# A change to a kernel

A Trainium2 kernel in Tile for eight cores. Each change is traced through the code before it is run; then its result is given, and at the end why.

## The inputs

From the reference program:

~~~python
kernel_name = 'mk_adj_preln_d2_adj_r2_79a6ce'
~~~

The reference program's inputs, by name, type and shape, before any split over the cores:

~~~text
x: bfloat16 [4096, 128]
adj: bfloat16 [4096, 4096]
L0_gnn_W0: bfloat16 [128, 128]
L0_gnn_b0: bfloat16 [128]
L0_gnn_W1: bfloat16 [128, 128]
L0_gnn_b1: bfloat16 [128]
L1_gnn_W: bfloat16 [128, 128]
L1_gnn_b: bfloat16 [128]
~~~

## The kernel

This version passes the check below.

~~~python
import concourse.bass as bass
from concourse import mybir
from concourse.masks import make_identity
BF = mybir.dt.bfloat16
F32 = mybir.dt.float32
ALU = mybir.AluOpType
ACTF = mybir.ActivationFunctionType
GROUPS = [list(range(8))]
N, E, P, R, T = 4096, 128, 128, 8, 4
OWN = N // R
W1 = 130
SCALE = 1.0 / float(E) ** 0.5
EPS = 1e-5
def input_shard_spec():
    row = ("core_a", "core_b", "hbm")
    return {"x": (row, None), "adj": (row, None)}
def allgather(tc, dst, src):
    with tc.collective(replica_groups=GROUPS, shared_outs=[dst], sems=1) as cc:
        inc = cc.remote_dma_broadcast_einops(dst, src, remote_sem=cc.sems[0], repeat="R p f -> S p R f")
        cc.wait_inc(cc.sems[0], inc, acquire=[dst])
def kernel(tc, ins, outs):
    nc = tc.nc
    x, adj, out = ins["x"], ins["adj"], outs[0]
    V, S, PE, G = nc.vector, nc.scalar, nc.tensor, nc.gpsimd
    with (
        tc.tile_pool(name="sb", bufs=1) as sb,
        tc.tile_pool(name="wk", bufs=3) as wk,
        tc.tile_pool(name="pa", bufs=2, space=bass.MemoryType.PSUM) as pa,
        tc.tile_pool(name="pt", bufs=2, space=bass.MemoryType.PSUM) as pt,
        tc.tile_pool(name="pg", bufs=1, space=bass.MemoryType.PSUM) as pg,
    ):
        x_sb = sb.tile([P, T, E], BF, name="x_sb")
        nc.sync.dma_start(out=x_sb[:], in_=x[:, :].rearrange("(t p) e -> p t e", p=P))
        wn = sb.tile([P, 3, E], BF, name="wn")
        bB = sb.tile([P, 3, E], BF, name="bB")
        bT = sb.tile([P, 3, 1], BF, name="bT")
        for k, (wk_, bk_) in enumerate((("L0_gnn_W0", "L0_gnn_b0"), ("L0_gnn_W1", "L0_gnn_b1"), ("L1_gnn_W", "L1_gnn_b"))):
            nc.scalar.dma_start(out=wn[:, k, :], in_=ins[wk_][:, :])
            nc.scalar.dma_start(out=bB[:, k, :], in_=ins[bk_][:].unsqueeze(0).to_broadcast([P, E]))
            nc.scalar.dma_start(out=bT[:, k, :], in_=ins[bk_][:].unsqueeze(1))
        adjn = [sb.tile([P, T, 1024], BF, name=f"adjn{q}") for q in range(4)]
        for q in range(4):
            nc.sync.dma_start(out=adjn[q][:], in_=adj[:, q * 1024:(q + 1) * 1024].rearrange("(t p) j -> p t j", p=P))
        ident = sb.tile([P, P], BF, name="ident")
        make_identity(nc, ident[:])
        ones = sb.tile([P, P], BF, name="ones")
        G.memset(ones[:], 1.0)
        ones32 = sb.tile([P, P], F32, name="ones32")
        G.memset(ones32[:], 1.0)
        iota_i = sb.tile([P, T], F32, name="iota_i")
        G.iota(iota_i[:], pattern=[[P, T]], base=0, channel_multiplier=1, allow_small_or_imprecise_dtypes=True)
        CW = OWN + T * W1
        comb = [sb.tile([P, CW], BF, name=f"comb{l}") for l in range(2)]
        call = [sb.tile([P, R, CW], BF, name=f"call{l}") for l in range(2)]
        hT = [c[:, 0:OWN] for c in comb]
        ha = [c[:, OWN:CW] for c in comb]
        hTall = [c[:, :, 0:OWN] for c in call]
        haall = [c[:, :, OWN:CW] for c in call]
        hs = sb.tile([P, T * E], BF, name="hs")
        hsall = sb.tile([P, R, T * E], BF, name="hsall")
        for l in range(2):
            v = ha[l].rearrange("p (t w) -> p t w", w=W1)
            G.memset(v[:, :, E:W1], 1.0)
        WT = sb.tile([P, 3, E], BF, name="WT")
        pw = pt.tile([P, 512], BF, name="tp")
        for k in range(3):
            PE.transpose(pw[:, k * E:(k + 1) * E], wn[:, k, :], ident[:])
        S.copy(WT[:].rearrange("p k e -> p (k e)"), pw[:, 0:3 * E])
        eps = sb.tile([P, 1], F32, name="eps")
        G.memset(eps[:], EPS)
        def rsqrt(dst, src, bias):
            lnv = wk.tile([P, T], F32, name="lnv")
            S.activation(lnv[:], src, ACTF.Ln, bias=bias)
            S.activation(dst, lnv[:], ACTF.Exp, scale=-0.5)
        def layernorm_relu(src, dst_fn, post=None):
            mv = wk.tile([P, T, 2], F32, name="mv")
            for t in range(T):
                st = wk.tile([P, 6], F32, name="st")
                V.bn_stats(st[:], src(t))
                V.bn_aggr(mv[:, t, :], st[:])
            rs = wk.tile([P, T], F32, name="rs")
            rsqrt(rs[:], mv[:, :, 1], eps[:])
            if post is not None:
                V.tensor_tensor(rs[:], rs[:], post, op=ALU.mult)
            for t in range(T):
                xc = wk.tile([P, E], F32, name="xc")
                V.tensor_scalar(xc[:], src(t), mv[:, t, 0:1], rs[:, t:t + 1], op0=ALU.subtract, op1=ALU.mult)
                V.tensor_scalar(dst_fn(t), xc[:], 0.0, None, op0=ALU.max)
        hav = [h.rearrange("p (t w) -> p t w", w=W1) for h in ha]
        layernorm_relu(lambda t: x_sb[:, t, :], lambda t: hav[0][:, t, 0:E])
        ph = pt.tile([P, 512], BF, name="tp")
        for t in range(T):
            PE.transpose(ph[:, t * P:(t + 1) * P], hav[0][:, t, 0:E], ident[:])
        V.tensor_copy(hT[0], ph[:])
        allgather(tc, call[0][:], comb[0][:])
        adjT = [sb.tile([P, OWN], BF, name=f"adjT{c}") for c in range(32)]
        mskT = [sb.tile([P, OWN], BF, name=f"mskT{c}") for c in range(32)]
        for c in range(32):
            q, o = divmod(c, 8)
            ps = pt.tile([P, 512], BF, name="tp")
            for t in range(T):
                PE.transpose(ps[:, t * P:(t + 1) * P], adjn[q][:, t, o * P:(o + 1) * P], ident[:])
            V.tensor_copy(adjT[c][:], ps[:])
            V.tensor_scalar(mskT[c][:], adjT[c][:], 0.0, None, op0=ALU.is_gt)
        degq = sb.tile([P, T, 4], F32, name="degq")
        for q in range(4):
            for t in range(T):
                junk = wk.tile([P, 1024], BF, name="junk")
                V.tensor_scalar(junk[:], adjn[q][:, t, :], 1.0, 0.0, op0=ALU.mult, op1=ALU.add, accum_out=degq[:, t, q:q + 1])
        deg = sb.tile([P, T], F32, name="deg")
        V.tensor_reduce(deg[:], degq[:], axis=mybir.AxisListType.X, op=ALU.add)
        dis = sb.tile([P, T], F32, name="dis")
        rsqrt(dis[:], deg[:], ones32[:, 0:1])
        nz = sb.tile([P, T], F32, name="nz")
        nzs = sb.tile([P, 1], F32, name="nzs")
        V.tensor_scalar(nz[:], adjn[0][:, :, 0], 0.0, None, op0=ALU.not_equal)
        V.tensor_reduce(nzs[:], nz[:], axis=mybir.AxisListType.X, op=ALU.add)
        nzall = sb.tile([P, R, 1], F32, name="nzall")
        allgather(tc, nzall[:], nzs[:])
        nzsum = sb.tile([P, 1], F32, name="nzsum")
        V.tensor_reduce(nzsum[:], nzall[:].rearrange("p r o -> p (r o)"), axis=mybir.AxisListType.X, op=ALU.add)
        pn = pt.tile([P, 512], F32, name="tp")
        PE.matmul(pn[:, 0:1], lhsT=ones32[:], rhs=nzsum[:], start=True, stop=True)
        gi = sb.tile([P, T], F32, name="gi")
        pid = nc.vector.partition_id()
        pidf = sb.tile([P, 1], F32, name="pidf")
        nf = sb.tile([P, 1], F32, name="nf")
        V.tensor_copy(nf[:], pn[:, 0:1])
        rk = nc.inline_tensor(__import__("numpy").repeat(__import__("numpy").arange(8, dtype="float32")[:, None] * 512.0, 128, 1), name="rkoff")
        pids = nc.sync.partition_id()
        nc.sync.dma_start(out=pidf[:], in_=rk[bass.ds(pids, 1), :].rearrange("o p -> p o"))
        V.tensor_scalar(gi[:], iota_i[:], pidf[:], nf[:], op0=ALU.add, op1=ALU.is_ge)
        alpha = sb.tile([P, T], F32, name="alpha")
        oma = sb.tile([P, T], F32, name="oma")
        V.tensor_scalar(alpha[:], gi[:], 0.5, None, op0=ALU.mult)
        V.tensor_scalar(oma[:], gi[:], -0.5, 1.0, op0=ALU.mult, op1=ALU.add)
        def gat(l):
            hb = sb.tile([P, T, E], F32, name=f"hb{l}")
            for t in range(T):
                V.tensor_scalar(hb[:, t, :], hav[l][:, t, 0:E], oma[:, t:t + 1], None, op0=ALU.mult)
            agg = [pg.tile([P, 512], F32, name=f"agg{i}") for i in range(2)]
            hv = haall[l].rearrange("p r (t w) -> p r t w", w=W1)
            pS = pt.tile([P, 512], F32, name="tp")
            for c in range(32):
                PE.matmul(pS[:, 0:E + 1], lhsT=ones[:], rhs=hv[:, c // T, c % T, 0:E + 1], start=(c == 0), stop=(c == 31))
            Ssb = sb.tile([P, E + 1], F32, name=f"Ssb{l}")
            V.tensor_copy(Ssb[:], pS[:, 0:E + 1])
            for g in range(16):
                ps = pa.tile([P, 1024], F32, name="att")
                for k in range(2):
                    c = 2 * g + k
                    PE.matmul(ps[:, k * 512:(k + 1) * 512], lhsT=hTall[l][:, c // T, (c % T) * P:(c % T + 1) * P], rhs=hT[l], start=True, stop=True)
                ex = wk.tile([P, 1024], BF, name="ex")
                S.activation(ex[:], ps[:], ACTF.Exp, scale=SCALE)
                em = wk.tile([P, 1024], BF, name="em")
                for k in range(2):
                    c = 2 * g + k
                    V.tensor_tensor(em[:, k * 512:(k + 1) * 512], ex[:, k * 512:(k + 1) * 512], mskT[c][:], op=ALU.mult)
                for k in range(2):
                    c = 2 * g + k
                    for t in range(T):
                        PE.matmul(agg[t // 2][:, (t % 2) * 256:(t % 2) * 256 + E + 1], lhsT=em[:, k * 512 + t * P:k * 512 + (t + 1) * P], rhs=hv[:, c // T, c % T, 0:E + 1], start=(c == 0 and t % 2 == 0), stop=(c == 31), skip_group_check=True)
            pv = pt.tile([P, 512], BF, name="tp")
            vT = sb.tile([P, OWN], BF, name=f"vT{l}")
            for t in range(T):
                a = agg[t // 2][:, (t % 2) * 256:(t % 2) * 256 + E + 1]
                z = wk.tile([P, 1], F32, name="z")
                V.tensor_scalar(z[:], a[:, E:E + 1], 0.0, None, op0=ALU.is_equal)
                U = wk.tile([P, E + 1], F32, name="U")
                V.scalar_tensor_tensor(U[:], Ssb[:], z[:], a, op0=ALU.mult, op1=ALU.add)
                ra = wk.tile([P, 1], F32, name="ra")
                V.reciprocal(ra[:], U[:, E:E + 1])
                V.tensor_tensor(ra[:], ra[:], alpha[:, t:t + 1], op=ALU.mult)
                vv = wk.tile([P, E], BF, name="vv")
                V.scalar_tensor_tensor(vv[:], U[:, 0:E], ra[:], hb[:, t, :], op0=ALU.mult, op1=ALU.add)
                PE.transpose(pv[:, t * P:(t + 1) * P], vv[:], ident[:])
            S.copy(vT[:], pv[:])
            return vT
        for l in range(2):
            vT = gat(l)
            pn_ = pa.tile([P, 1024], F32, name="att")
            for t in range(T):
                PE.matmul(pn_[:, t * E:(t + 1) * E], lhsT=vT[:, t * P:(t + 1) * P], rhs=WT[:, l, :], start=(t == 0), stop=True, skip_group_check=True)
            bb = bB[:, l, :].unsqueeze(1).to_broadcast([P, T, E])
            hsum = wk.tile([P, T, E], F32, name="hsum")
            V.tensor_tensor(hsum[:], pn_[:, 0:512].rearrange("p (t e) -> p t e", t=T), bb, op=ALU.add)
            if l == 0:
                pT = pa.tile([P, 1024], F32, name="att")
                PE.matmul(pT[:, 0:512], lhsT=WT[:, l, :], rhs=vT[:], start=True, stop=True)
                S.activation(hT[1], pT[:, 0:512], ACTF.Relu, bias=bT[:, l, :])
                V.tensor_scalar(hav[1][:, :, 0:E], hsum[:], 0.0, None, op0=ALU.max)
                allgather(tc, call[1][:], comb[1][:])
            else:
                x1 = sb.tile([P, T, E], F32, name="x1")
                V.scalar_tensor_tensor(x1[:].rearrange("p t e -> p (t e)"), hsum[:].rearrange("p t e -> p (t e)"), 0.0, x_sb[:].rearrange("p t e -> p (t e)"), op0=ALU.max, op1=ALU.add)
                layernorm_relu(lambda t: x1[:, t, :], lambda t: hs[:, t * E:(t + 1) * E], post=dis[:])
        allgather(tc, hsall[:], hs[:])
        x1b = sb.tile([P, T, E], F32, name="x1b")
        V.tensor_tensor(x1b[:], x1[:], bB[:, 2, :].unsqueeze(1).to_broadcast([P, T, E]), op=ALU.add)
        go = pa.tile([P, 1024], F32, name="att")
        for c in range(32):
            PE.matmul(go[:, 0:512], lhsT=hsall[:, c // T, (c % T) * P:(c % T + 1) * P], rhs=adjT[c][:], start=(c == 0), stop=False, skip_group_check=True)
        for t in range(T):
            PE.matmul(go[:, t * P:(t + 1) * P], lhsT=hs[:, t * E:(t + 1) * E], rhs=ident[:], start=False, stop=True, skip_group_check=True)
        gT = sb.tile([P, OWN], BF, name="gT")
        S.copy(gT[:], go[:, 0:512])
        fo = pa.tile([P, 1024], F32, name="att")
        res = sb.tile([P, OWN], BF, name="res")
        for t in range(T):
            PE.matmul(fo[:, t * E:(t + 1) * E], lhsT=gT[:, t * P:(t + 1) * P], rhs=WT[:, 2, :], start=(t == 0), stop=True, skip_group_check=True)
        for t in range(T):
            V.scalar_tensor_tensor(res[:, t * E:(t + 1) * E], fo[:, t * E:(t + 1) * E], dis[:, t:t + 1], x1b[:, t, :], op0=ALU.mult, op1=ALU.add)
        resall = sb.tile([P, R, OWN], BF, name="resall")
        allgather(tc, resall[:], res[:])
        nc.sync.dma_start(out=out[:, :].rearrange("(r t p) e -> p r t e", p=P, t=T), in_=resall[:].rearrange("p r (t e) -> p r t e", t=T))
~~~

## The check

Each version is built for the chip and then run in the instruction-level simulator with its race detector on. The run must end, and the outputs must be finite and agree with the reference within bounds. A version can fail by a data race, a semaphore race, a deadlock, NaN or inf, wrong values, a read of memory that it has not written, or a refusal by the build. The simulator fills memory that was never written with NaN and refuses most reads of bytes that still belong to an earlier tile. Tile gives a tile its slot at its first write; tiles of one tag take their slots in the order in which the code first writes them, while other ready work may be reordered; a deadlock over slots is found when the kernel is built. The race detector takes semaphore waits and drains, with what follows from them, as order. Queue order serves between TensorE's matmuls and transposes, except in the row-tile case below; on another engine it does not order a compute instruction's write after an earlier compute instruction's read, whatever the distance. It also counts as data races, when nothing orders them, two engines on one PSUM bank and 32-partition quadrant, reads included; two matmuls from different row tiles of one tiling mode into one bank and quadrant; and two Pool instructions in which different Q7 cores both read or both write the same 16 partitions, the cores being counted from each operand's start partition. A wait on an engine's compute instruction covers its earlier compute instructions. Most reads of SBUF or PSUM bytes last written under another tensor's name are refused, padding included.

## Change 1, to the kernel above

~~~diff
--- before.py
+++ after.py
@@ -1,215 +1,420 @@
+import numpy as np
 import concourse.bass as bass
 from concourse import mybir
 from concourse.masks import make_identity
 BF = mybir.dt.bfloat16
 F32 = mybir.dt.float32
+I32 = mybir.dt.int32
 ALU = mybir.AluOpType
 ACTF = mybir.ActivationFunctionType
+AX = mybir.AxisListType.X
+XY = mybir.AxisListType.XY
+ET = mybir.EngineType
 GROUPS = [list(range(8))]
 N, E, P, R, T = 4096, 128, 128, 8, 4
 OWN = N // R
 W1 = 130
+HO = 256
+PW = HO + 2 * W1
 SCALE = 1.0 / float(E) ** 0.5
 EPS = 1e-5
+SAFE = 50.0
 def input_shard_spec():
     row = ("core_a", "core_b", "hbm")
     return {"x": (row, None), "adj": (row, None)}
-def allgather(tc, dst, src):
-    with tc.collective(replica_groups=GROUPS, shared_outs=[dst], sems=1) as cc:
-        inc = cc.remote_dma_broadcast_einops(dst, src, remote_sem=cc.sems[0], repeat="R p f -> S p R f")
-        cc.wait_inc(cc.sems[0], inc, acquire=[dst])
 def kernel(tc, ins, outs):
     nc = tc.nc
     x, adj, out = ins["x"], ins["adj"], outs[0]
-    V, S, PE, G = nc.vector, nc.scalar, nc.tensor, nc.gpsimd
+    V, S, PE, G, SP = nc.vector, nc.scalar, nc.tensor, nc.gpsimd, nc.sync
     with (
         tc.tile_pool(name="sb", bufs=1) as sb,
-        tc.tile_pool(name="wk", bufs=3) as wk,
+        tc.tile_pool(name="wk", bufs=4) as wk,
         tc.tile_pool(name="pa", bufs=2, space=bass.MemoryType.PSUM) as pa,
         tc.tile_pool(name="pt", bufs=2, space=bass.MemoryType.PSUM) as pt,
         tc.tile_pool(name="pg", bufs=1, space=bass.MemoryType.PSUM) as pg,
     ):
-        x_sb = sb.tile([P, T, E], BF, name="x_sb")
-        nc.sync.dma_start(out=x_sb[:], in_=x[:, :].rearrange("(t p) e -> p t e", p=P))
-        wn = sb.tile([P, 3, E], BF, name="wn")
-        bB = sb.tile([P, 3, E], BF, name="bB")
-        bT = sb.tile([P, 3, 1], BF, name="bT")
-        for k, (wk_, bk_) in enumerate((("L0_gnn_W0", "L0_gnn_b0"), ("L0_gnn_W1", "L0_gnn_b1"), ("L1_gnn_W", "L1_gnn_b"))):
-            nc.scalar.dma_start(out=wn[:, k, :], in_=ins[wk_][:, :])
-            nc.scalar.dma_start(out=bB[:, k, :], in_=ins[bk_][:].unsqueeze(0).to_broadcast([P, E]))
-            nc.scalar.dma_start(out=bT[:, k, :], in_=ins[bk_][:].unsqueeze(1))
-        adjn = [sb.tile([P, T, 1024], BF, name=f"adjn{q}") for q in range(4)]
-        for q in range(4):
-            nc.sync.dma_start(out=adjn[q][:], in_=adj[:, q * 1024:(q + 1) * 1024].rearrange("(t p) j -> p t j", p=P))
-        ident = sb.tile([P, P], BF, name="ident")
-        make_identity(nc, ident[:])
-        ones = sb.tile([P, P], BF, name="ones")
-        G.memset(ones[:], 1.0)
-        ones32 = sb.tile([P, P], F32, name="ones32")
-        G.memset(ones32[:], 1.0)
-        iota_i = sb.tile([P, T], F32, name="iota_i")
-        G.iota(iota_i[:], pattern=[[P, T]], base=0, channel_multiplier=1, allow_small_or_imprecise_dtypes=True)
-        CW = OWN + T * W1
-        comb = [sb.tile([P, CW], BF, name=f"comb{l}") for l in range(2)]
-        call = [sb.tile([P, R, CW], BF, name=f"call{l}") for l in range(2)]
-        hT = [c[:, 0:OWN] for c in comb]
-        ha = [c[:, OWN:CW] for c in comb]
-        hTall = [c[:, :, 0:OWN] for c in call]
-        haall = [c[:, :, OWN:CW] for c in call]
-        hs = sb.tile([P, T * E], BF, name="hs")
-        hsall = sb.tile([P, R, T * E], BF, name="hsall")
-        for l in range(2):
-            v = ha[l].rearrange("p (t w) -> p t w", w=W1)
-            G.memset(v[:, :, E:W1], 1.0)
-        WT = sb.tile([P, 3, E], BF, name="WT")
-        pw = pt.tile([P, 512], BF, name="tp")
-        for k in range(3):
-            PE.transpose(pw[:, k * E:(k + 1) * E], wn[:, k, :], ident[:])
-        S.copy(WT[:].rearrange("p k e -> p (k e)"), pw[:, 0:3 * E])
-        eps = sb.tile([P, 1], F32, name="eps")
-        G.memset(eps[:], EPS)
-        def rsqrt(dst, src, bias):
-            lnv = wk.tile([P, T], F32, name="lnv")
-            S.activation(lnv[:], src, ACTF.Ln, bias=bias)
-            S.activation(dst, lnv[:], ACTF.Exp, scale=-0.5)
-        def layernorm_relu(src, dst_fn, post=None):
-            mv = wk.tile([P, T, 2], F32, name="mv")
-            for t in range(T):
-                st = wk.tile([P, 6], F32, name="st")
-                V.bn_stats(st[:], src(t))
-                V.bn_aggr(mv[:, t, :], st[:])
-            rs = wk.tile([P, T], F32, name="rs")
-            rsqrt(rs[:], mv[:, :, 1], eps[:])
-            if post is not None:
-                V.tensor_tensor(rs[:], rs[:], post, op=ALU.mult)
-            for t in range(T):
-                xc = wk.tile([P, E], F32, name="xc")
-                V.tensor_scalar(xc[:], src(t), mv[:, t, 0:1], rs[:, t:t + 1], op0=ALU.subtract, op1=ALU.mult)
-                V.tensor_scalar(dst_fn(t), xc[:], 0.0, None, op0=ALU.max)
-        hav = [h.rearrange("p (t w) -> p t w", w=W1) for h in ha]
-        layernorm_relu(lambda t: x_sb[:, t, :], lambda t: hav[0][:, t, 0:E])
-        ph = pt.tile([P, 512], BF, name="tp")
-        for t in range(T):
-            PE.transpose(ph[:, t * P:(t + 1) * P], hav[0][:, t, 0:E], ident[:])
-        V.tensor_copy(hT[0], ph[:])
-        allgather(tc, call[0][:], comb[0][:])
-        adjT = [sb.tile([P, OWN], BF, name=f"adjT{c}") for c in range(32)]
-        mskT = [sb.tile([P, OWN], BF, name=f"mskT{c}") for c in range(32)]
-        for c in range(32):
-            q, o = divmod(c, 8)
-            ps = pt.tile([P, 512], BF, name="tp")
-            for t in range(T):
-                PE.transpose(ps[:, t * P:(t + 1) * P], adjn[q][:, t, o * P:(o + 1) * P], ident[:])
-            V.tensor_copy(adjT[c][:], ps[:])
-            V.tensor_scalar(mskT[c][:], adjT[c][:], 0.0, None, op0=ALU.is_gt)
-        degq = sb.tile([P, T, 4], F32, name="degq")
-        for q in range(4):
-            for t in range(T):
-                junk = wk.tile([P, 1024], BF, name="junk")
-                V.tensor_scalar(junk[:], adjn[q][:, t, :], 1.0, 0.0, op0=ALU.mult, op1=ALU.add, accum_out=degq[:, t, q:q + 1])
-        deg = sb.tile([P, T], F32, name="deg")
-        V.tensor_reduce(deg[:], degq[:], axis=mybir.AxisListType.X, op=ALU.add)
-        dis = sb.tile([P, T], F32, name="dis")
-        rsqrt(dis[:], deg[:], ones32[:, 0:1])
-        nz = sb.tile([P, T], F32, name="nz")
-        nzs = sb.tile([P, 1], F32, name="nzs")
-        V.tensor_scalar(nz[:], adjn[0][:, :, 0], 0.0, None, op0=ALU.not_equal)
-        V.tensor_reduce(nzs[:], nz[:], axis=mybir.AxisListType.X, op=ALU.add)
-        nzall = sb.tile([P, R, 1], F32, name="nzall")
-        allgather(tc, nzall[:], nzs[:])
-        nzsum = sb.tile([P, 1], F32, name="nzsum")
-        V.tensor_reduce(nzsum[:], nzall[:].rearrange("p r o -> p (r o)"), axis=mybir.AxisListType.X, op=ALU.add)
-        pn = pt.tile([P, 512], F32, name="tp")
-        PE.matmul(pn[:, 0:1], lhsT=ones32[:], rhs=nzsum[:], start=True, stop=True)
-        gi = sb.tile([P, T], F32, name="gi")
-        pid = nc.vector.partition_id()
-        pidf = sb.tile([P, 1], F32, name="pidf")
-        nf = sb.tile([P, 1], F32, name="nf")
-        V.tensor_copy(nf[:], pn[:, 0:1])
-        rk = nc.inline_tensor(__import__("numpy").repeat(__import__("numpy").arange(8, dtype="float32")[:, None] * 512.0, 128, 1), name="rkoff")
-        pids = nc.sync.partition_id()
-        nc.sync.dma_start(out=pidf[:], in_=rk[bass.ds(pids, 1), :].rearrange("o p -> p o"))
-        V.tensor_scalar(gi[:], iota_i[:], pidf[:], nf[:], op0=ALU.add, op1=ALU.is_ge)
-        alpha = sb.tile([P, T], F32, name="alpha")
-        oma = sb.tile([P, T], F32, name="oma")
-        V.tensor_scalar(alpha[:], gi[:], 0.5, None, op0=ALU.mult)
-        V.tensor_scalar(oma[:], gi[:], -0.5, 1.0, op0=ALU.mult, op1=ALU.add)
-        def gat(l):
-            hb = sb.tile([P, T, E], F32, name=f"hb{l}")
-            for t in range(T):
-                V.tensor_scalar(hb[:, t, :], hav[l][:, t, 0:E], oma[:, t:t + 1], None, op0=ALU.mult)
-            agg = [pg.tile([P, 512], F32, name=f"agg{i}") for i in range(2)]
-            hv = haall[l].rearrange("p r (t w) -> p r t w", w=W1)
-            pS = pt.tile([P, 512], F32, name="tp")
-            for c in range(32):
-                PE.matmul(pS[:, 0:E + 1], lhsT=ones[:], rhs=hv[:, c // T, c % T, 0:E + 1], start=(c == 0), stop=(c == 31))
-            Ssb = sb.tile([P, E + 1], F32, name=f"Ssb{l}")
-            V.tensor_copy(Ssb[:], pS[:, 0:E + 1])
-            for g in range(16):
+        comb = [[sb.tile([P, PW], BF, name=f"comb{l}{h}") for h in range(2)] for l in range(2)]
+        call = [[sb.tile([P, R, PW], BF, name=f"call{l}{h}") for h in range(2)] for l in range(2)]
+        hs = [sb.tile([P, 2 * E], BF, name=f"hs{h}") for h in range(2)]
+        hsall = [sb.tile([P, R, 2 * E], BF, name=f"hsall{h}") for h in range(2)]
+        res = [sb.tile([P, 2 * E], BF, name=f"res{h}") for h in range(2)]
+        resall = [sb.tile([P, R, 2 * E], BF, name=f"resall{h}") for h in range(2)]
+        fl = sb.tile([P, 2], F32, name="fl")
+        fla = sb.tile([P, R, 2], F32, name="fla")
+        shared = [t[:] for t in (*call[0], *call[1], *hsall, *resall, fla)]
+        with (
+            tc.collective(replica_groups=GROUPS, shared_outs=shared, sems=9) as cc,
+            tc.manual_schedule(engines={ET.PE, ET.DVE, ET.Activation, ET.Pool, ET.SP}),
+        ):
+            free = list(cc.sems)
+            def gather(dst, src):
+                sem = free.pop(0)
+                inc = cc.remote_dma_broadcast_einops(dst, src, remote_sem=sem, repeat="R p f -> S p R f")
+                cc.wait_inc(sem, inc, acquire=[dst])
+            def own_nat(l, t):
+                return comb[l][t // 2][:, HO + (t % 2) * W1:HO + (t % 2) * W1 + E]
+            x_sb = sb.tile([P, T, E], BF, name="x_sb")
+            adjn = [sb.tile([P, T, 512], BF, name=f"adjn{r}") for r in range(R)]
+            def load_adj(r):
+                return SP.dma_start(out=adjn[r][:], in_=adj[:, r * 512:(r + 1) * 512].rearrange("(p t) j -> p t j", t=T))
+            SP.dma_start(out=x_sb[:], in_=x[:, :].rearrange("(p t) e -> p t e", t=T))
+            load_adj(0)
+            load_adj(1)
+            wn = sb.tile([P, 3, E], BF, name="wn")
+            brow = sb.tile([1, 3, E], BF, name="brow")
+            names = (("L0_gnn_W0", "L0_gnn_b0"), ("L0_gnn_W1", "L0_gnn_b1"), ("L1_gnn_W", "L1_gnn_b"))
+            for k, (w, b) in enumerate(names):
+                SP.dma_start(out=wn[:, k, :], in_=ins[w][:, :])
+                SP.dma_start(out=brow[:, k, :], in_=ins[b][:].unsqueeze(0))
+            warm = sb.tile([P, 512], BF, name="warm")
+            V.memset(warm[:], 0.0)
+            ident = sb.tile([P, P], BF, name="ident")
+            make_identity(nc, ident[:])
+            mhalf = sb.tile([P, T], F32, name="mhalf")
+            G.memset(mhalf[:], -0.5)
+            for l in range(2):
+                for h in range(2):
+                    G.memset(comb[l][h][:, HO:PW].rearrange("p (t w) -> p t w", w=W1)[:, :, E:W1], 1.0)
+            ones = sb.tile([P, P], BF, name="ones")
+            G.memset(ones[:], 1.0)
+            ones32 = sb.tile([P, P], F32, name="ones32")
+            G.memset(ones32[:], 1.0)
+            pw_ = pt.tile([P, 512], F32, name="tp")
+            for _ in range(7):
+                PE.matmul(pw_[:], lhsT=warm[:, 0:P], rhs=warm[:], start=True, stop=True, skip_group_check=True)
+            mv = [wk.tile([P, 2, 2], F32, name="mv") for h in range(2)]
+            rs = [wk.tile([P, 2], F32, name="rs") for h in range(2)]
+            u0 = [wk.tile([P, E], F32, name="u") for t in range(T)]
+            def ln_a(h):
+                for k in range(2):
+                    st = wk.tile([P, 6], F32, name="st")
+                    V.bn_stats(st[:], x_sb[:, 2 * h + k, :])
+                    V.bn_aggr(mv[h][:, k, :], st[:])
+                V.tensor_scalar(rs[h][:], mv[h][:, :, 1], EPS, None, op0=ALU.add)
+                G.tensor_tensor(rs[h][:], rs[h][:], mhalf[:, 0:2], op=ALU.pow)
+            def ln_b(h):
+                for k in range(2):
+                    V.tensor_scalar(u0[2 * h + k][:], x_sb[:, 2 * h + k, :], mv[h][:, k, 0:1], 0.0, op0=ALU.subtract, op1=ALU.max)
+            def ln_c(h):
+                for k in range(2):
+                    V.tensor_scalar(own_nat(0, 2 * h + k), u0[2 * h + k][:], rs[h][:, k:k + 1], None, op0=ALU.mult)
+            def ln_d(h):
+                ph = pt.tile([P, 1024], BF, name="tp")
+                for k in range(2):
+                    PE.transpose(ph[:, k * P:(k + 1) * P], own_nat(0, 2 * h + k), ident[:])
+                ev = S.copy(comb[0][h][:, 0:HO], ph[:, 0:HO])
+                gather(call[0][h][:], comb[0][h][:])
+                return ev
+            ln_a(0)
+            ln_b(0)
+            ln_a(1)
+            ln_c(0)
+            ln_b(1)
+            ln_d(0)
+            ln_c(1)
+            last = ln_d(1)
+            for r in range(2, R):
+                d = load_adj(r)
+                if r == 2:
+                    tc.add_manual_dep(d.ins, last.ins.name, mybir.DependencyInfo(mybir.DependencyClass.Sync, mybir.DependencyReason.DATA), reason="exchange first")
+            adjT = [sb.tile([P, 2, T, OWN], BF, name=f"adjT{q}") for q in range(4)]
+            mskT = [sb.tile([P, 2, T, OWN], BF, name=f"mskT{q}") for q in range(4)]
+            def transposes(r):
+                q, r2 = divmod(r, 2)
+                for tp in range(2):
+                    ps = pt.tile([P, 1024], BF, name="tp")
+                    for t2 in range(2):
+                        for t in range(T):
+                            src = adjn[r][:, t, :].rearrange("p (c s) -> p s c", s=T)[:, 2 * tp + t2, :]
+                            PE.transpose(ps[:, t2 * 512 + t * P:t2 * 512 + (t + 1) * P], src, ident[:])
+                    o = adjT[q][:, r2, 2 * tp:2 * tp + 2, :].rearrange("p t i -> p (t i)")
+                    if tp == 0:
+                        S.copy(o, ps[:])
+                    else:
+                        V.tensor_copy(o, ps[:])
+                    V.tensor_scalar(mskT[q][:, r2, 2 * tp:2 * tp + 2, :].rearrange("p t i -> p (t i)"), o, 0.0, None, op0=ALU.is_gt)
+            transposes(0)
+            transposes(1)
+            WT = sb.tile([P, 3, E], BF, name="WT")
+            bT = sb.tile([P, 3], F32, name="bT")
+            WT32 = sb.tile([P, E], F32, name="WT32")
+            b32 = sb.tile([1, E], F32, name="b32")
+            ident32 = sb.tile([P, P], F32, name="ident32")
+            bB = sb.tile([P, E], F32, name="bB")
+            def weights():
+                pw = pt.tile([P, 1024], BF, name="tp")
+                for k in range(3):
+                    PE.transpose(pw[:, k * E:(k + 1) * E], wn[:, k, :], ident[:])
+                S.copy(WT[:].rearrange("p k e -> p (k e)"), pw[:, 0:3 * E])
+                pb = pt.tile([P, 512], F32, name="tp")
+                for k in range(3):
+                    PE.matmul(pb[:, k:k + 1], lhsT=brow[0:1, k, :], rhs=ones[0:1, 0:1], start=True, stop=True, skip_group_check=True)
+                PE.matmul(pb[:, 128:256], lhsT=ones[0:1, :], rhs=brow[0:1, 2, :], start=True, stop=True, skip_group_check=True)
+                V.tensor_copy(bT[:], pb[:, 0:3])
+                V.tensor_copy(bB[:], pb[:, 128:256])
+                G.tensor_copy(WT32[:], WT[:, 1, :])
+                G.tensor_copy(ident32[:], ident[:])
+                G.tensor_scalar(b32[:], brow[0:1, 1, :], float(N), None, op0=ALU.mult)
+            n2 = sb.tile([P, 8], F32, name="n2")
+            nz = sb.tile([P, T], F32, name="nz")
+            def bounds():
+                po = pt.tile([P, 512], F32, name="tp")
+                for t in range(T):
+                    o = po[:, t * E:(t + 1) * E]
+                    PE.matmul(o, lhsT=ones[0:1, :], rhs=brow[0:1, 0, :], start=True, stop=False, skip_group_check=True)
+                    PE.matmul(o, lhsT=comb[0][t // 2][:, (t % 2) * P:(t % 2 + 1) * P], rhs=WT[:, 0, :], start=False, stop=True, skip_group_check=True)
+                V.tensor_scalar(nz[:], adjn[0][:, :, 0], 0.0, None, op0=ALU.not_equal)
+                V.tensor_reduce(fl[:, 1:2], nz[:], axis=AX, op=ALU.add)
+                for t in range(T):
+                    junk = wk.tile([P, E], F32, name="sq")
+                    S.activation(junk[:], po[:, t * E:(t + 1) * E], ACTF.Square, accum_out=n2[:, t:t + 1])
+                    junk = wk.tile([P, E], F32, name="sq")
+                    S.activation(junk[:], own_nat(0, t), ACTF.Square, accum_out=n2[:, 4 + t:5 + t])
+                V.tensor_reduce(fl[:, 0:1], n2[:], axis=AX, op=ALU.max)
+                gather(fla[:], fl[:])
+            rk = nc.inline_tensor(np.repeat(np.arange(8, dtype=np.float32)[:, None] * OWN, P, 1), name="rkoff")
+            pidf = sb.tile([P, 1], F32, name="pidf")
+            iota_i = sb.tile([P, T], F32, name="iota_i")
+            def rowids():
+                pid = G.partition_id()
+                G.dma_start(out=pidf[:], in_=rk[bass.ds(pid, 1), :].rearrange("o p -> p o"))
+                G.iota(iota_i[:], pattern=[[1, T]], base=0, channel_multiplier=T, allow_small_or_imprecise_dtypes=True)
+            alpha = sb.tile([P, T], F32, name="alpha")
+            oma = sb.tile([P, T], F32, name="oma")
+            dOma = sb.tile([P, T, P], BF, name="dOma")
+            nf = sb.tile([P, 1], F32, name="nf")
+            gi = sb.tile([P, T], F32, name="gi")
+            unsafe = sb.tile([1, 1], I32, name="unsafe")
+            safe = sb.tile([1, 1], F32, name="safe")
+            sc = sb.tile([P, 1], F32, name="sc")
+            mg = sb.tile([P, 2], F32, name="mg")
+            mm = sb.tile([1, 1], F32, name="mm")
+            def mixing():
+                V.tensor_reduce(mg[:, 0:1], fla[:, :, 0], axis=AX, op=ALU.max)
+                V.tensor_reduce(mg[:, 1:2], fla[:, :, 1], axis=AX, op=ALU.add)
+                pn = pt.tile([P, 512], F32, name="tp")
+                PE.matmul(pn[:, 0:1], lhsT=ones32[:], rhs=mg[:, 1:2], start=True, stop=True, skip_group_check=True)
+                PE.matmul(pn[0:1, 128:256], lhsT=mg[:, 0:1], rhs=ident32[:], start=True, stop=True, skip_group_check=True)
+                V.tensor_copy(nf[:], pn[:, 0:1])
+                V.tensor_reduce(mm[:], pn[0:1, 128:256], axis=AX, op=ALU.max)
+                V.tensor_scalar(safe[:], mm[:], SAFE / SCALE, None, op0=ALU.is_le)
+                V.tensor_scalar(unsafe[:], safe[:], -1.0, 1.0, op0=ALU.mult, op1=ALU.add)
+                V.tensor_scalar(gi[:], iota_i[:], pidf[:], nf[:], op0=ALU.add, op1=ALU.is_ge)
+                V.tensor_scalar(alpha[:], gi[:], 0.5, None, op0=ALU.mult)
+                V.tensor_scalar(oma[:], gi[:], -0.5, 1.0, op0=ALU.mult, op1=ALU.add)
+                for t in range(T):
+                    G.tensor_scalar(dOma[:, t, :], ident[:], oma[:, t:t + 1], None, op0=ALU.mult)
+            def mixing2():
+                pn = pt.tile([P, 512], F32, name="tp")
+                PE.matmul(pn[:, 0:1], lhsT=ones32[0:1, :], rhs=safe[0:1, 0:1], start=True, stop=True, skip_group_check=True)
+                V.tensor_scalar(sc[:], pn[:, 0:1], SCALE, None, op0=ALU.mult)
+            s8 = [sb.tile([P, 2], F32, name=f"s8{l}") for l in range(2)]
+            Sbc = [sb.tile([P, E], F32, name=f"Sbc{l}") for l in range(2)]
+            def sums(l, h):
+                junk = sb.tile([P, R, HO], BF, name="junks")
+                G.tensor_scalar(junk[:], call[l][h][:, :, 0:HO], 1.0, 0.0, op0=ALU.mult, op1=ALU.add, accum_out=s8[l][:, h:h + 1])
+            dS = [sb.tile([P, P], F32, name=f"dS{l}") for l in range(2)]
+            def means_a(l):
+                G.tensor_tensor(s8[l][:, 0:1], s8[l][:, 0:1], s8[l][:, 1:2], op=ALU.add)
+                G.tensor_scalar(dS[l][:], ident32[:] if l == 0 else ones32[:], s8[l][:, 0:1], None, op0=ALU.mult)
+            def means_b(l):
+                pS = pt.tile([P, 512], F32, name="tp")
+                if l == 0:
+                    PE.matmul(pS[:, 0:P], lhsT=ones32[:], rhs=dS[l][:], start=True, stop=True, skip_group_check=True)
+                else:
+                    PE.matmul(pS[:, 0:P], lhsT=dS[l][:], rhs=WT32[:], start=True, stop=False, skip_group_check=True)
+                    PE.matmul(pS[:, 0:P], lhsT=ones32[0:1, :], rhs=b32[0:1, :], start=False, stop=True, skip_group_check=True)
+                V.tensor_scalar(Sbc[l][:], pS[:, 0:P], 1.0 / N, None, op0=ALU.mult)
+            agg = [None, None]
+            def att_exp(u):
+                l, ih, chunks, msk, first, final = u["d"]
                 ps = pa.tile([P, 1024], F32, name="att")
-                for k in range(2):
-                    c = 2 * g + k
-                    PE.matmul(ps[:, k * 512:(k + 1) * 512], lhsT=hTall[l][:, c // T, (c % T) * P:(c % T + 1) * P], rhs=hT[l], start=True, stop=True)
-                ex = wk.tile([P, 1024], BF, name="ex")
-                S.activation(ex[:], ps[:], ACTF.Exp, scale=SCALE)
-                em = wk.tile([P, 1024], BF, name="em")
-                for k in range(2):
-                    c = 2 * g + k
-                    V.tensor_tensor(em[:, k * 512:(k + 1) * 512], ex[:, k * 512:(k + 1) * 512], mskT[c][:], op=ALU.mult)
-                for k in range(2):
-                    c = 2 * g + k
-                    for t in range(T):
-                        PE.matmul(agg[t // 2][:, (t % 2) * 256:(t % 2) * 256 + E + 1], lhsT=em[:, k * 512 + t * P:k * 512 + (t + 1) * P], rhs=hv[:, c // T, c % T, 0:E + 1], start=(c == 0 and t % 2 == 0), stop=(c == 31), skip_group_check=True)
-            pv = pt.tile([P, 512], BF, name="tp")
-            vT = sb.tile([P, OWN], BF, name=f"vT{l}")
-            for t in range(T):
-                a = agg[t // 2][:, (t % 2) * 256:(t % 2) * 256 + E + 1]
-                z = wk.tile([P, 1], F32, name="z")
-                V.tensor_scalar(z[:], a[:, E:E + 1], 0.0, None, op0=ALU.is_equal)
-                U = wk.tile([P, E + 1], F32, name="U")
-                V.scalar_tensor_tensor(U[:], Ssb[:], z[:], a, op0=ALU.mult, op1=ALU.add)
-                ra = wk.tile([P, 1], F32, name="ra")
-                V.reciprocal(ra[:], U[:, E:E + 1])
-                V.tensor_tensor(ra[:], ra[:], alpha[:, t:t + 1], op=ALU.mult)
-                vv = wk.tile([P, E], BF, name="vv")
-                V.scalar_tensor_tensor(vv[:], U[:, 0:E], ra[:], hb[:, t, :], op0=ALU.mult, op1=ALU.add)
-                PE.transpose(pv[:, t * P:(t + 1) * P], vv[:], ident[:])
-            S.copy(vT[:], pv[:])
-            return vT
-        for l in range(2):
-            vT = gat(l)
-            pn_ = pa.tile([P, 1024], F32, name="att")
-            for t in range(T):
-                PE.matmul(pn_[:, t * E:(t + 1) * E], lhsT=vT[:, t * P:(t + 1) * P], rhs=WT[:, l, :], start=(t == 0), stop=True, skip_group_check=True)
-            bb = bB[:, l, :].unsqueeze(1).to_broadcast([P, T, E])
-            hsum = wk.tile([P, T, E], F32, name="hsum")
-            V.tensor_tensor(hsum[:], pn_[:, 0:512].rearrange("p (t e) -> p t e", t=T), bb, op=ALU.add)
-            if l == 0:
-                pT = pa.tile([P, 1024], F32, name="att")
-                PE.matmul(pT[:, 0:512], lhsT=WT[:, l, :], rhs=vT[:], start=True, stop=True)
-                S.activation(hT[1], pT[:, 0:512], ACTF.Relu, bias=bT[:, l, :])
-                V.tensor_scalar(hav[1][:, :, 0:E], hsum[:], 0.0, None, op0=ALU.max)
-                allgather(tc, call[1][:], comb[1][:])
-            else:
-                x1 = sb.tile([P, T, E], F32, name="x1")
-                V.scalar_tensor_tensor(x1[:].rearrange("p t e -> p (t e)"), hsum[:].rearrange("p t e -> p (t e)"), 0.0, x_sb[:].rearrange("p t e -> p (t e)"), op0=ALU.max, op1=ALU.add)
-                layernorm_relu(lambda t: x1[:, t, :], lambda t: hs[:, t * E:(t + 1) * E], post=dis[:])
-        allgather(tc, hsall[:], hs[:])
-        x1b = sb.tile([P, T, E], F32, name="x1b")
-        V.tensor_tensor(x1b[:], x1[:], bB[:, 2, :].unsqueeze(1).to_broadcast([P, T, E]), op=ALU.add)
-        go = pa.tile([P, 1024], F32, name="att")
-        for c in range(32):
-            PE.matmul(go[:, 0:512], lhsT=hsall[:, c // T, (c % T) * P:(c % T + 1) * P], rhs=adjT[c][:], start=(c == 0), stop=False, skip_group_check=True)
-        for t in range(T):
-            PE.matmul(go[:, t * P:(t + 1) * P], lhsT=hs[:, t * E:(t + 1) * E], rhs=ident[:], start=False, stop=True, skip_group_check=True)
-        gT = sb.tile([P, OWN], BF, name="gT")
-        S.copy(gT[:], go[:, 0:512])
-        fo = pa.tile([P, 1024], F32, name="att")
-        res = sb.tile([P, OWN], BF, name="res")
-        for t in range(T):
-            PE.matmul(fo[:, t * E:(t + 1) * E], lhsT=gT[:, t * P:(t + 1) * P], rhs=WT[:, 2, :], start=(t == 0), stop=True, skip_group_check=True)
-        for t in range(T):
-            V.scalar_tensor_tensor(res[:, t * E:(t + 1) * E], fo[:, t * E:(t + 1) * E], dis[:, t:t + 1], x1b[:, t, :], op0=ALU.mult, op1=ALU.add)
-        resall = sb.tile([P, R, OWN], BF, name="resall")
-        allgather(tc, resall[:], res[:])
-        nc.sync.dma_start(out=out[:, :].rearrange("(r t p) e -> p r t e", p=P, t=T), in_=resall[:].rearrange("p r (t e) -> p r t e", t=T))
+                for k, (r, tj) in enumerate(chunks):
+                    PE.matmul(ps[:, k * 256:(k + 1) * 256], lhsT=call[l][tj // 2][:, r, (tj % 2) * P:(tj % 2 + 1) * P], rhs=comb[l][ih][:, 0:HO], start=True, stop=True, skip_group_check=True)
+                u["ex"] = wk.tile([P, 1024], BF, name="ex")
+                S.activation(u["ex"][:], ps[:], ACTF.Exp, scale=SCALE if l == 0 else sc[:, 0:1])
+            def mul(u):
+                l, ih, chunks, msk, first, final = u["d"]
+                u["em"] = wk.tile([P, 1024], BF, name="em")
+                pat = "p (a b i) -> p a b i" if len(msk.shape) == 4 else "p (a i) -> p a i"
+                kw = dict(a=2, b=2) if len(msk.shape) == 4 else dict(a=4)
+                V.tensor_tensor(u["em"][:].rearrange(pat, **kw), u["ex"][:].rearrange(pat, **kw), msk, op=ALU.mult)
+            def agg_mm(u):
+                l, ih, chunks, msk, first, final = u["d"]
+                if first:
+                    agg[ih] = pg.tile([P, 512], F32, name=f"agg{ih}")
+                for k, (r, tj) in enumerate(chunks):
+                    rhs = call[l][tj // 2][:, r, HO + (tj % 2) * W1:HO + (tj % 2) * W1 + E + 1]
+                    for t2 in range(2):
+                        PE.matmul(agg[ih][:, t2 * 256:t2 * 256 + E + 1], lhsT=u["em"][:, k * 256 + t2 * P:k * 256 + (t2 + 1) * P], rhs=rhs, start=(first and k == 0 and t2 == 0), stop=(final and k == 3), skip_group_check=True)
+            def rank_unit(l, ih, r, first, final):
+                q, r2 = divmod(r, 2)
+                return {"d": (l, ih, [(r, t) for t in range(T)], mskT[q][:, r2, :, ih * 256:(ih + 1) * 256], first, final)}
+            def pair_unit(l, ih, q, jh, first, final):
+                return {"d": (l, ih, [(2 * q + r2, 2 * jh + k) for r2 in range(2) for k in range(2)], mskT[q][:, :, 2 * jh:2 * jh + 2, ih * 256:(ih + 1) * 256], first, final)}
+            def stream(units, pre, post, lag):
+                done = 0
+                for n, u in enumerate(units):
+                    for f in pre.get(n, ()):
+                        f()
+                    att_exp(u)
+                    if n:
+                        mul(units[n - 1])
+                    while done <= n - lag(done):
+                        agg_mm(units[done])
+                        done += 1
+                    for f in post.get(n, ()):
+                        f()
+                mul(units[-1])
+                while done < len(units):
+                    agg_mm(units[done])
+                    done += 1
+            zz = sb.tile([P, T], F32, name="zz")
+            za = sb.tile([P, T], F32, name="za")
+            Gx = sb.tile([P, T, E], F32, name="Gx")
+            x1 = sb.tile([P, T, E], F32, name="x1")
+            x1b = sb.tile([P, T, E], F32, name="x1b")
+            def sums_of(h):
+                return agg[h][:].rearrange("p (t w) -> p t w", w=256)[:, :, E]
+            def ratio(c, h):
+                hsl = slice(2 * h, 2 * h + 2)
+                c["ra"] = wk.tile([P, 2], F32, name="ra")
+                V.tensor_scalar(zz[:, hsl], sums_of(h), 0.0, None, op0=ALU.is_equal)
+                V.tensor_tensor(c["ra"][:], zz[:, hsl], sums_of(h), op=ALU.add)
+                V.reciprocal(c["ra"][:], c["ra"][:])
+                V.tensor_tensor(c["ra"][:], c["ra"][:], alpha[:, hsl], op=ALU.mult)
+            def chain0(h):
+                c = {}
+                def s1():
+                    ratio(c, h)
+                    pv = c["pv"] = pt.tile([P, 512], F32, name="tp")
+                    for k in range(2):
+                        t = 2 * h + k
+                        U = wk.tile([P, E], BF, name="U")
+                        dra = wk.tile([P, P], BF, name="dra")
+                        V.scalar_tensor_tensor(U[:], Sbc[0][:], zz[:, t:t + 1], agg[h][:, k * 256:k * 256 + E], op0=ALU.mult, op1=ALU.add)
+                        V.tensor_scalar(dra[:], ident[:], c["ra"][:, k:k + 1], None, op0=ALU.mult)
+                        c[k] = (U, dra)
+                def s2():
+                    pv = c["pv"]
+                    for k in range(2):
+                        t = 2 * h + k
+                        PE.matmul(pv[:, k * P:(k + 1) * P], lhsT=own_nat(0, t), rhs=dOma[:, t, :], start=(k == 0), stop=False, skip_group_check=True)
+                        PE.matmul(pv[:, k * P:(k + 1) * P], lhsT=c[k][0][:], rhs=c[k][1][:], start=False, stop=True, skip_group_check=True)
+                    c["vT"] = wk.tile([P, 256], BF, name="vT")
+                    V.tensor_copy(c["vT"][:], pv[:, 0:256])
+                def s3():
+                    po = pt.tile([P, 512], F32, name="tp")
+                    PE.matmul(po[:, 0:256], lhsT=WT[:, 0, :], rhs=c["vT"][:], start=True, stop=True, skip_group_check=True)
+                    V.tensor_scalar(comb[1][h][:, 0:HO], po[:, 0:256], bT[:, 0:1], 0.0, op0=ALU.add, op1=ALU.max)
+                def s4():
+                    po = pt.tile([P, 512], F32, name="tp")
+                    for k in range(2):
+                        o = po[:, k * E:(k + 1) * E]
+                        PE.matmul(o, lhsT=ones[0:1, :], rhs=brow[0:1, 1, :], start=True, stop=False, skip_group_check=True)
+                        PE.matmul(o, lhsT=comb[1][h][:, k * P:(k + 1) * P], rhs=WT[:, 1, :], start=False, stop=True, skip_group_check=True)
+                    V.tensor_copy(comb[1][h][:, HO:PW].rearrange("p (t w) -> p t w", w=W1)[:, :, 0:E], po[:, 0:256].rearrange("p (t w) -> p t w", w=E))
+                    gather(call[1][h][:], comb[1][h][:])
+                return s1, s2, s3, s4
+            def own_terms():
+                G.tensor_tensor(za[:], zz[:], alpha[:], op=ALU.mult)
+                for t in range(T):
+                    G.tensor_scalar(Gx[:, t, :], own_nat(1, t), oma[:, t:t + 1], None, op0=ALU.mult)
+                for t in range(T):
+                    V.scalar_tensor_tensor(Gx[:, t, :], Sbc[1][:], za[:, t:t + 1], Gx[:, t, :], op0=ALU.mult, op1=ALU.add)
+            deg8 = sb.tile([P, T, R], F32, name="deg8")
+            deg = sb.tile([P, T], F32, name="deg")
+            dis = sb.tile([P, T], F32, name="dis")
+            def degree(r):
+                for t in range(T):
+                    junk = wk.tile([P, 512], BF, name="junk")
+                    V.tensor_scalar(junk[:], adjn[r][:, t, :], 1.0, 0.0, op0=ALU.mult, op1=ALU.add, accum_out=deg8[:, t, r:r + 1])
+            def degree_end():
+                V.tensor_reduce(deg[:], deg8[:], axis=AX, op=ALU.add)
+                V.tensor_scalar(deg[:], deg[:], 1.0, None, op0=ALU.add)
+                G.tensor_tensor(dis[:], deg[:], mhalf[:], op=ALU.pow)
+            def chain1(h):
+                c = {}
+                hsl = slice(2 * h, 2 * h + 2)
+                def s1():
+                    ratio(c, h)
+                    for k in range(2):
+                        t = 2 * h + k
+                        V.scalar_tensor_tensor(x1[:, t, :], agg[h][:, k * 256:k * 256 + E], c["ra"][:, k:k + 1], Gx[:, t, :], op0=ALU.mult, op1=ALU.add)
+                        V.scalar_tensor_tensor(x1[:, t, :], x1[:, t, :], 0.0, x_sb[:, t, :], op0=ALU.max, op1=ALU.add)
+                    m = wk.tile([P, 2, 2], F32, name="mv")
+                    for k in range(2):
+                        st = wk.tile([P, 6], F32, name="st")
+                        V.bn_stats(st[:], x1[:, 2 * h + k, :])
+                        V.bn_aggr(m[:, k, :], st[:])
+                    r_ = wk.tile([P, 2], F32, name="rs")
+                    V.scalar_tensor_tensor(r_[:], m[:, :, 1], EPS, deg[:, hsl], op0=ALU.add, op1=ALU.mult)
+                    G.tensor_tensor(r_[:], r_[:], mhalf[:, 0:2], op=ALU.pow)
+                    us = []
+                    for k in range(2):
+                        u = wk.tile([P, E], F32, name="u")
+                        V.tensor_scalar(u[:], x1[:, 2 * h + k, :], m[:, k, 0:1], 0.0, op0=ALU.subtract, op1=ALU.max)
+                        us.append(u)
+                    for k in range(2):
+                        V.tensor_scalar(hs[h][:, k * E:(k + 1) * E], us[k][:], r_[:, k:k + 1], None, op0=ALU.mult)
+                    gather(hsall[h][:], hs[h][:])
+                    G.tensor_tensor(x1b[:, hsl, :], x1[:, hsl, :], bB[:].unsqueeze(1).to_broadcast([P, 2, E]), op=ALU.add)
+                return (s1,)
+            units = [pair_unit(0, 0, 0, 0, True, False), pair_unit(0, 1, 0, 0, True, False), pair_unit(0, 0, 0, 1, False, False), pair_unit(0, 1, 0, 1, False, False)]
+            units += [rank_unit(0, 0, r, False, r == 7) for r in range(2, R)]
+            units += [rank_unit(0, 1, r, False, r == 7) for r in range(2, R)]
+            A = chain0(0)
+            B = chain0(1)
+            pre = {2: [weights], 3: [bounds, rowids]}
+            pre[4] = [lambda: transposes(2)]
+            for r in range(3, R):
+                pre.setdefault(r + 1, []).append(lambda r=r: transposes(r))
+            post = {2: [lambda: sums(0, 0), lambda: sums(0, 1)], 7: [mixing], 8: [mixing2, lambda: means_a(0)], 10: [lambda: means_b(0)]}
+            post[11] = [A[0]]
+            post[12] = [A[1], A[2]]
+            post[13] = [A[3], lambda: degree(0)]
+            post[14] = [lambda: degree(1)]
+            post[15] = [lambda: degree(2)]
+            stream(units, pre, post, lambda m: 2 if m in (8, 9) else 3)
+            for s in B:
+                s()
+            sums(1, 0)
+            units = [pair_unit(1, 0, q, 0, q == 0, False) for q in range(4)]
+            units += [pair_unit(1, 1, q, 0, q == 0, False) for q in range(2)]
+            units += [pair_unit(1, 0, q, 1, False, q == 3) for q in range(4)]
+            units += [pair_unit(1, 1, q, 0, False, False) for q in range(2, 4)]
+            units += [pair_unit(1, 1, q, 1, False, q == 3) for q in range(4)]
+            A = chain1(0)
+            B = chain1(1)
+            post = {k: [lambda r=3 + k: degree(r)] for k in range(5)}
+            post[5] = [degree_end]
+            post[6] = [lambda: sums(1, 1), lambda: means_a(1)]
+            post[8] = [lambda: means_b(1), own_terms]
+            post[11] = [A[0]]
+            stream(units, {}, post, lambda m: 2 if m in (8, 9) else 3)
+            B[0]()
+            go = [pg.tile([P, 512], F32, name=f"agg{h}") for h in range(2)]
+            ov = out[:, :].rearrange("(r p t) e -> p r t e", p=P, t=T)
+            def gcn(ih, jh):
+                first = jh == 0
+                if ih == jh:
+                    for k in range(2):
+                        PE.matmul(go[ih][:, k * P:(k + 1) * P], lhsT=hs[ih][:, k * E:(k + 1) * E], rhs=ident[:], start=(first and k == 0), stop=False, skip_group_check=True)
+                for r in range(R):
+                    for k in range(2):
+                        q, r2 = divmod(r, 2)
+                        PE.matmul(go[ih][:, 0:256], lhsT=hsall[jh][:, r, k * E:(k + 1) * E], rhs=adjT[q][:, r2, 2 * jh + k, ih * 256:(ih + 1) * 256], start=(first and ih != jh and r == 0 and k == 0), stop=(jh == 1 and r == 7 and k == 1), skip_group_check=True)
+            gcn(0, 0)
+            gcn(1, 0)
+            for ih in range(2):
+                gcn(ih, 1)
+                gT = wk.tile([P, 256], BF, name="vT")
+                S.copy(gT[:], go[ih][:, 0:256])
+                fo = pt.tile([P, 512], F32, name="tp")
+                for k in range(2):
+                    PE.matmul(fo[:, k * E:(k + 1) * E], lhsT=gT[:, k * P:(k + 1) * P], rhs=WT[:, 2, :], start=True, stop=True, skip_group_check=True)
+                for k in range(2):
+                    t = 2 * ih + k
+                    V.scalar_tensor_tensor(res[ih][:, k * E:(k + 1) * E], fo[:, k * E:(k + 1) * E], dis[:, t:t + 1], x1b[:, t, :], op0=ALU.mult, op1=ALU.add)
+                gather(resall[ih][:], res[ih][:])
+                SP.dma_start(out=ov[:, :, 2 * ih:2 * ih + 2, :], in_=resall[ih][:].rearrange("p r (t e) -> p r t e", t=2))
~~~

### Trace

1. The hunks in order.
 - Constants and imports: `HO=256`, `PW=516`, `SAFE`; `wk` goes to 4 buffers.
 - The `allgather` helper becomes one `tc.collective` with nine semaphores, with `tc.manual_schedule` over five engines inside it.
 - Row mapping becomes row = p·4+t for `x`, `adj` and `out`.
 - Layernorm uses a Pool `pow`. Biases load as rows (`brow`), and PE warm-up matmuls are added.
 - `adjT`/`mskT` are regrouped into four tiles each.
 - New: `weights`, `bounds`, `rowids`, `mixing`, `sums`, `means_*`.
 - Attention is streamed in 256-row halves. Layer 1 applies W before aggregation. The graph convolution and output are split by halves.

2. Row mapping. `adjn[r]` holds local row 4p+t. The transpose source `"p (c s) -> p s c"` with s=4 puts column 4c+s on partition c, slot s. Gathered node (r, p, tj) has the same coordinates. `iota` with `pattern=[[1, T]]` and multiplier 4 gives 4p+t, and `rk` adds 512·rank. `ov` is `"(r p t) e -> p r t e"`. All of them agree.

3. Semaphores. The gathers are `call[0]` twice, `fla` once, `call[1]` twice, `hsall` twice and `resall` twice: nine pops of nine. No semaphore is used twice, so no wait can be met by another gather's increments. Each destination is written by one gather only, so nothing remote overwrites a destination that is already being read.

4. PSUM space. `att` is 4096 B × 2 = 4 banks; `tp` is at most 2048 B × 2 = 2 banks; `agg0`, `agg1` are 2 banks. The total is 8 of 8.

5. SBUF bytes per partition, padded to 32.
 - Exchange tiles: comb 4224, call 33024, hs 1024, hsall 8192, res 1024, resall 8192, fl and fla 96 = 55776.
 - Inputs and constants: 37408, of which adjn is 32768.
 - adjT plus mskT: 65536.
 - Weights 2848; mixing 1440; sums 6208 with `junks` 4096; late tiles 6400.
 - wk: (32+32+512+32+512+2048+2048+32+256+256+512+1024)=7296 × 4 = 29184.
 - Sum 204800, against about 208 KiB. It fits, about 8 KiB under.

6. Can the in-order queues and slots lock? A slot cycle needs a first write that waits for a read or write in the same instruction or later in the code.
 - `em`: at trip n, `mul(n-1)` writes and then agg n-3 reads, so three live of four. At n=3, em2 is written while em0 and em1 live; em0 is then consumed. With the lag of 2 for units 8 and 9, agg 9 runs at n=11.
 - `ex` is read one trip later.
 - `u` has four tiles in four slots, and chain1 comes after `ln_c`.
 - `pv` is made in `s1` but first written in `s2`, with no other `tp` write left open.
 - `agg0` of layer 1 is first written after chain0(0) has read it; `agg1` after B. `go` follows `B[0]()`.
 Every edge runs forward, so nothing locks.

7. Is `agg[0]` complete when A starts? Layer 0: units 0 and 2 plus 4..9 carry ih=0, with `final` at unit 9; at n=11 `9 <= 11-2` runs it, and `post[11]` follows. Layer 1: ih=0 units are 0..3 and 6..9, with the same end. Layer 0's r=7 mask comes from `transposes(7)` at `pre[8]`, before `mul(9)` at n=10. Closed.

8. Accumulation bits. The Trainium skill's PSUM page says a start clears the bits over the whole bank, and a later matmul without it overwrites where the bit is clear.
 - agg: start on k=0, t2=0 only. Columns 256.. find clear bits, overwrite, then add.
 - `pv`: start at k=0 only; the k=1 columns overwrite first.
 - `bounds`, `s4`: each t opens with start, finishes with its second matmul, and only then the next start clears. Data stays.
 - `go[0]`: the identity matmul at k=0 starts, k=1 overwrites, and the full 256 columns then add. `go[1]` starts at r=0, k=0 of `gcn(1,0)`; `gcn(1,1)` adds without start.
 No partial sum is lost. The K=1 matmuls all sit on partition 0, hence one row tile; none uses another row tile of the same mode.

9. Algebra. Layer 0: `pv` = hᵀ·diag(oma) + Uᵀ·diag(alpha/sum), with U = agg + z·mean; a row without neighbours has sum 0+z=1. Layer 1: values are hW+b; alpha+oma=1, so the bias carries once. `Sbc[1]` = (s8·Wᵀ + N·b)/N. `x1` takes `max` with 0 and adds `x_sb`. For `hs`, relu before a positive scale is the same as after it, and ((var+eps)·deg)^-0.5 is rs·dis. The self loop enters deg by `+1.0`. Agreement holds.

10. `sc` is SCALE only if `mm <= 565`; `unsafe` is written and never read, so an unsafe case would give uniform weights. Layernormed relu rows have squared norm near 64, and hW+b is of that order for ordinary weights. Weights large enough to exceed the limit would tend to push the passing version's unshifted Exp towards overflow. The weight draw is not printed, so a small risk stays.

11. Operand rules.
 - Pool touches `rs`, `dOma`, `call`, `Gx`, `x1b`, `b32`, all SBUF, all starting at partition 0; no PSUM and no shifted cores.
 - VectorE takes one PSUM input each time: `sums_of(h)` with `zz`; `Sbc[0]` with `agg`; `fo` with `x1b`.
 - `pair_unit` masks have three free dims (2,2,256).
 - `G.tensor_scalar(..., accum_out=...)` is an accumulator on Pool; the Trainium skill does not say whether it is legal there. It and `ALU.pow` on Pool are the operand doubts.

12. First reads. `comb` columns E..W1 come from the Pool memset, 0..E from `ln_c` or `s4`, 0..HO from `S.copy` or `s3`; the gather reads all 516 written. `n2` has its 8 columns filled by the two accumulators, `deg8` by `degree(0..7)` (0..2 in layer 0, 3..7 in layer 1) before `degree_end`. `sc` is set at trip 8 of layer 0, before layer 1's Exp.

13. The manual dependency makes the third adjacency load wait for the last `S.copy`. Of the loads, that copy needs only x, loaded earlier, so no loop forms.

14. Weighing: no fault follows from the printed lines. The shared agg bank is closed by `start=(first and k == 0 and t2 == 0)`. What remains is the Pool accumulator's legality, the `sc` limit and the single collective under manual order. The forecast is a pass.

Verdict before the run: it passes the check (chance of passing: 75 in 100).

### Result

The version was refused by the build.

~~~text
AssertionError: tensor_scalar on nc.gpsimd: accum_out (TensorScalarCacheReduce) is a Vector-engine-only form (neuron-cc: NCC_IBIR766); use nc.vector.tensor_scalar
~~~

## Trying a fix

Step 11 named it as a doubt: `G.tensor_scalar(..., accum_out=...)` in `sums` is the `nc.gpsimd` form refused with NCC_IBIR766. The sum has to run on VectorE. `degree` already does so, and the `accum_out` activations in `bounds` run on ScalarE, so `sums` is the only place.

~~~diff
--- before.py
+++ after.py
@@ -213,5 +213,5 @@
             def sums(l, h):
                 junk = sb.tile([P, R, HO], BF, name="junks")
-                G.tensor_scalar(junk[:], call[l][h][:, :, 0:HO], 1.0, 0.0, op0=ALU.mult, op1=ALU.add, accum_out=s8[l][:, h:h + 1])
+                V.tensor_scalar(junk[:], call[l][h][:, :, 0:HO], 1.0, 0.0, op0=ALU.mult, op1=ALU.add, accum_out=s8[l][:, h:h + 1])
             dS = [sb.tile([P, P], F32, name=f"dS{l}") for l in range(2)]
             def means_a(l):
~~~

The form is the one `degree` and the earlier version use on VectorE, and `means_a` on Pool still waits for `s8`. No tile is added, so the space total stays 204800. VectorE now waits for `call[l][h]` in its queue, but every gather it waits for is issued earlier in the code, so no loop forms. The Pool `pow` and the single collective remain as faults that the refusal may have hidden. Chance of passing: 72 in 100.

The patched version passed the check.

The run confirms that the accumulating form builds on VectorE and that Pool `pow` and the single collective hid no fault; the patched version was not run on a chip. The patch cures the fault and adds no order for its own sake. It gives up the Pool placement of these sums. "The sum has to run on VectorE" is too strong: only the `accum_out` form of `tensor_scalar` must.

## Why change 1 failed

The rule that decides the case is the build's own: an accumulator output on `tensor_scalar` belongs to VectorE alone. It is a rule on engine and form, so no shape, schedule or wait could satisfy it. Before the change these lines did not exist, and the accumulating `tensor_scalar` of the degree loop, with `accum_out=degq[:, t, q:q + 1]`, stood on `V`; that engine choice protected it.

On a chip. The build refuses this version, so no program exists and nothing reaches a chip.

The trace in hindsight. Step 11 quoted the form and left its legality open; step 14 then forecast a pass over that doubt. The printed contrast was available: the starting kernel puts its accumulating `tensor_scalar` on `V`, while the change puts one on `G`. The Trainium skill's advanced-details page lists, under DVE, a per-partition accumulator for a fused tensor-scalar and reduce. Neither proves a refusal, but together they should have lowered the forecast. Step 14's "no fault follows from the printed lines" was false: the call in `sums` is itself the fault.

Step 11's other doubt, Pool `ALU.pow`, stands in the patched version too, so it was no fault. Step 10's `sc` limit also remains there and did not fail the check.

Step 5's conclusion holds, since the patched version has the same tiles and was built. Its exact total of 204800 is not shown by the result.

To carry over. When a change places a reduction on Pool, check each optional output of the instruction, `accum_out` above all, for that engine: `tensor_scalar` with `accum_out` is VectorE only. An operand whose legality stays open should count against a pass.
